# A change to a kernel

A Trainium2 kernel in Tile for eight cores. Each change is traced through the code before it is run; then its result is given, and at the end why.

## The inputs

From the reference program:

~~~python
kernel_name = 'mk_decoder_preln_d1_seqx_r4_62aa09'
~~~

The reference program's inputs, by name, type and shape, before any split over the cores:

~~~text
x: bfloat16 [16, 256, 512]
ctx_2048: bfloat16 [16, 256, 512]
L0_attn_w_down_q: bfloat16 [384, 512]
L0_attn_b_down_q: bfloat16 [384]
L0_attn_w_up_q: bfloat16 [512, 384]
L0_attn_b_up_q: bfloat16 [512]
L0_attn_w_down_kv: bfloat16 [128, 512]
L0_attn_b_down_kv: bfloat16 [128]
L0_attn_w_up_k: bfloat16 [512, 128]
L0_attn_b_up_k: bfloat16 [512]
L0_attn_w_up_v: bfloat16 [512, 128]
L0_attn_b_up_v: bfloat16 [512]
L0_attn_wq_r: bfloat16 [512, 384]
L0_attn_bq_r: bfloat16 [512]
L0_attn_wk_r: bfloat16 [512, 128]
L0_attn_bk_r: bfloat16 [512]
L0_attn_wo: bfloat16 [512, 512]
L0_attn_bo: bfloat16 [512]
L0_xattn_ssm_kernel: bfloat16 [32, 512]
L0_xattn_D: bfloat16 [32]
L0_ffn_router_w: bfloat16 [512, 16]
L0_ffn_gate_w: bfloat16 [16, 512, 192]
L0_ffn_up_w: bfloat16 [16, 512, 192]
L0_ffn_down_w: bfloat16 [16, 192, 512]
~~~

## The kernel

This version passes the check below. Parts that the changes do not touch are left out, as marked.

~~~python
import numpy as np
from contextlib import ExitStack
import concourse.bass as bass
import concourse.tile as tile
from concourse import mybir
from concourse.libnrt import PhysicalAddress, logical_to_physical_core_id
from concourse.replica_groups import get_dma_mask_from_physical
F32 = mybir.dt.float32
F32R = mybir.dt.float32r
BF = mybir.dt.bfloat16
I32 = mybir.dt.int32
U32 = mybir.dt.uint32
AF = mybir.ActivationFunctionType
ALU = mybir.AluOpType
AX = mybir.AxisListType
P = 128
D = 512
NT = 4
NE = 16
FF = 192
CAP = 256
SL = 64
ROW = 258
BIG = 1 << 20
def input_shard_spec():
    b = ("core_a", "core_b", "hbm")
    return {"x": (b, None, None), "ctx_2048": (b, None, None)}
def _rope_tables():
    exps = np.arange(0, 4, 2, dtype=np.float64)
    tn = (1.0 / (10000.0**exps / 512.0)).astype(np.float32)
    ang = np.outer(np.arange(256, dtype=np.float32), tn).astype(np.float32).astype(np.float64)
    cos, sin = np.cos(ang), np.sin(ang)
    tab = np.zeros((64, 256), np.float32)
    for f in range(4):
        i = f // 2
        tab[f] = cos[:, i] - 1.0
        tab[32 + f] = (-sin[:, i]) if f % 2 == 0 else sin[:, i]
    return tab
def kernel(tc, ins, outs):
    import ml_dtypes
    nc = tc.nc
    out = outs[0]
    PE, V, A, G, S = nc.tensor, nc.vector, nc.scalar, nc.gpsimd, nc.sync
    eye = np.eye(P, dtype=np.float32)
    sel = np.zeros((P, P), np.float32)
    psel = np.zeros((P, P), np.float32)
    for c in range(4):
        sel[c, c] = 1.0
        sel[32 + c, c] = 1.0
        psel[c, c] = 1.0
        psel[c ^ 1, 32 + c] = 1.0
    upper = np.triu(np.ones((P, P), np.float32), 1)
    s4 = np.zeros((P, 4), np.float32)
    for j in range(4):
        for g in range(4):
            s4[32 * j + g, g] = 1.0
    iota16 = np.tile(np.arange(NE, dtype=np.float32), (P, 1))
    cst = np.concatenate([eye, psel, sel, upper, s4, iota16, iota16 * CAP], axis=1)
    NC = cst.shape[1]
    cdram = nc.inline_tensor(np.ascontiguousarray(cst.astype(ml_dtypes.bfloat16)), name="consts")
    rdram = nc.inline_tensor(_rope_tables(), name="ropetab")
    tokid = np.full((P, 9), BIG, np.int32)
    for t in range(NT):
        for k in range(2):
            tokid[:, 2 * t + k] = k * 256 + (t % 2) * P + np.arange(P)
    tdram = nc.inline_tensor(tokid, name="tokid")
    kscr = nc.dram_tensor("kscr", [32, 640], BF)
    xd = [nc.dram_tensor(f"xdisp{b}", [NE * CAP, ROW], F32) for b in range(2)]
    rd = [nc.dram_tensor(f"rret{b}", [512, D], BF) for b in range(2)]
    scat = {}
    def scatter(key, *a, **kw):
        ins_ = G.indirect_dma_start(*a, **kw)
        for o in scat.setdefault(key, []):
            tc.declare_no_dep(ins_.ins, o.ins, reason="distinct rows")
        scat[key].append(ins_)
    es = ExitStack()
    pc = es.enter_context(tc.tile_pool(name="pc", bufs=1))
    pw = es.enter_context(tc.tile_pool(name="pw", bufs=2))
    ar = es.enter_context(tc.tile_pool(name="arena", bufs=1))
    ph = {"es": None}
    def phase(nb, ns=0):
        if ph["es"] is not None:
            ph["es"].close()
        e_ = ph["es"] = ExitStack()
        n = ph["n"] = ph.get("n", 0) + 1
        def pool(kind, bufs):
            return e_.enter_context(
                tc.tile_pool(name=f"{kind}{n}", bufs=bufs, space=bass.MemoryType.PSUM, reuse_waits="tile")
            )
        ph["pp"] = pool("pp", nb)
        if ns:
            ph["s"] = pool("ps", ns)
    def bank(dt=F32, shape=(P, 512)):
        return ph["pp"].tile(list(shape), dt, name="bank", tag="bank")
    def sbank():
        return ph["s"].tile([P, 2, 512], F32, name="s_", tag="s_")
    phase(8)
    R1, R2, R3 = 0, 74 * 1024, 120 * 1024
    cur = {}
    def at(region, shape, dt, name, off=None, bufs=1):
        n = int(np.prod(shape[1:])) * mybir.dt.size(dt)
        if off is not None:
            cur[region] = off
        o = cur.get(region, 0)
        cur[region] = o + -(-n // 32) * 32 * bufs
        return ar.tile(list(shape), dt, name=name, tag=name, offset=region + o, bufs=bufs)
    A.preload_act_table_set("natural_log_exp_and_others")
    xb = at(R1, (P, NT, D), BF, "xb")
    xv = ins["x"][:, :, :].rearrange("b (s p) d -> p (b s) d", p=P)
    S.dma_start(xb[:, 0:2, :], xv[:, 0:2, :])
    C = pc.tile([P, NC], BF, name="C")
    A.dma_start(C[:], cdram[:, :])
    S.dma_start(xb[:, 2:4, :], xv[:, 2:4, :])
    eyeB, pselB, selB, upB = C[:, 0:128], C[:, 128:256], C[:, 256:384], C[:, 384:512]
    W = {}
    def load_nat(name, rows, cols, region=R1):
        t = at(region, (P, rows // P, cols), BF, "n_" + name)
        S.dma_start(t[:], ins["L0_attn_" + name][:, :].rearrange("(r p) c -> p r c", p=P))
        W[name] = t
    load_nat("w_down_q", 384, 512)
    load_nat("w_down_kv", 128, 512)
    kn = at(R1, (32, 640), BF, "kn")
    G.memset(kn[:], 0.0)
    S.dma_start(kn[:, 127:639], ins["L0_xattn_ssm_kernel"][:, :])
    dn = pc.tile([32, 1], BF, name="dn")
    S.dma_start(dn[:], ins["L0_xattn_D"][:].rearrange("(p o) -> p o", o=1))
    cx = at(R1, (P, NT, D), BF, "cx")
    S.dma_start(cx[:], ins["ctx_2048"][:, :, :].rearrange("b (s p) d -> p (b s) d", p=P))
    bT = at(R1, (24, P), BF, "bT")
    r0 = 0
    for name, n in (("b_down_q", 3), ("b_down_kv", 1), ("b_up_q", 4), ("bq_r", 4), ("b_up_k", 4), ("bk_r", 4), ("b_up_v", 4)):
        S.dma_start(bT[r0 : r0 + n, :], ins["L0_attn_" + name][:].rearrange("(r p) -> r p", p=P))
        r0 += n
    load_nat("w_up_k", 512, 128)
    load_nat("wk_r", 512, 128)
    load_nat("w_up_q", 512, 384)
    load_nat("wq_r", 512, 384)
    tab = at(R1, (64, 256), F32, "tab")
    S.dma_start(tab[:], rdram[:, :])
    brow = at(R1, (1, D), BF, "brow")
    S.dma_start(brow[:], ins["L0_attn_bo"][:].rearrange("(o d) -> o d", o=1))
    load_nat("w_up_v", 512, 128)
    tok = pc.tile([P, 9], I32, name="tok")
    S.dma_start(tok[:], tdram[:, :])
    rwB = pc.tile([P, 4, NE], BF, name="rwB")
    S.dma_start(rwB[:], ins["L0_ffn_router_w"][:, :].rearrange("(k p) e -> p k e", p=P))
    load_nat("wo", 512, 512)
    epsT = pc.tile([P, 1], F32, name="epsT")
    V.memset(epsT[:], 1e-5)
    oneB = pc.tile([P, P], BF, name="oneB")
    V.memset(oneB[:], 1.0)
    eyeF = pc.tile([P, P], F32, name="eyeF")
    V.tensor_copy(eyeF[:], eyeB)
    io16 = pc.tile([P, 2 * NE], F32, name="io16")
    G.tensor_copy(io16[:], C[:, 516 : 516 + 2 * NE])
    ioC = io16[:, NE : 2 * NE]
    selR = at(R1, (P, P), F32R, "selR")
    G.tensor_copy(selR[:], selB)
    seltR = at(R2, (P, 4, P), F32R, "seltR")
    for g in range(4):
        G.tensor_copy(seltR[:, g, :], C[:, 512 + g : 513 + g].to_broadcast([P, P]))
    rw = pc.tile([P, 4, NE], F32R, name="rw")
    G.tensor_copy(rw[:], rwB[:])
    nhalf = pc.tile([P, 1], F32, name="nhalf")
    V.memset(nhalf[:], -0.5)
    def ln_stats(src, pool=False):
        st = pw.tile([P, 6], F32, name="st", tag="st", bufs=4)
        V.bn_stats(st[:], src)
        mv = pw.tile([P, 2], F32, name="mv", tag="mv", bufs=4)
        V.bn_aggr(mv[:], st[:])
        rs = pw.tile([P, 2], F32, name="rs", tag="rs", bufs=4)
        if pool:
            G.tensor_scalar(rs[:, 1:2], mv[:, 1:2], 1e-5, None, op0=ALU.add)
            G.tensor_tensor(rs[:, 0:1], rs[:, 1:2], nhalf[:], op=ALU.pow)
            return mv[:, 0:1], rs[:, 0:1]
        A.activation(rs[:, 1:2], mv[:, 1:2], AF.Ln, bias=epsT[:, 0:1])
        A.activation(rs[:, 0:1], rs[:, 1:2], AF.Exp, scale=-0.5)
        return mv[:, 0:1], rs[:, 0:1]
    xnT = at(R1, (P, 4, 512), F32R, "xnT")
    mvs = pc.tile([P, NT, 2], F32, name="mvs")
    rss = pc.tile([P, 2, NT], F32, name="rss")
    for t0 in range(0, NT, 2):
        for t in range(t0, t0 + 2):
            st = pw.tile([P, 6], F32, name="st", tag="st", bufs=4)
# ... lines 185 to 188 left out
    for t in range(NT):
        mean, rstd = mvs[:, t, 0:1], rss[:, 0, t : t + 1]
        xn = at(R1, (P, D), F32, "xn", bufs=2) if t == 0 else ar.tile([P, D], F32, name="xn", tag="xn", bufs=2, offset=xn_off)
        if t == 0:
            xn_off = R1 + cur[R1] - 2 * 2048
        V.tensor_scalar(xn[:], xb[:, t, :], mean, rstd, op0=ALU.subtract, op1=ALU.mult)
        tp = bank()
# ... lines 196 to 198 left out
    evi = [0]
    def evac(dst, src):
        evi[0] += 1
        if evi[0] % 2:
            V.tensor_copy(dst, src)
        else:
            A.copy(dst, src)
    def wtrans(names, cblks, rblks, dt, name, region=R1):
        T = at(region, (P, cblks, rblks * P), dt, name)
# ... lines 208 to 220 left out
    def wrope(n, cblks, name):
        T = at(R1, (P, cblks, P), F32R, name)
        b_ = bank()
        for cb in range(cblks):
            PE.matmul(b_[:, P * cb : P * cb + P], lhsT=W[n][:, 0, P * cb : P * cb + P], rhs=pselB, start=True, stop=True)
        evac(T[:].rearrange("p a b -> p (a b)"), b_[:, : cblks * P])
        return T
    WdqT = wtrans(["w_down_q"], 4, 3, F32R, "WdqT")
    WdkvT = wtrans(["w_down_kv"], 4, 1, F32R, "WdkvT")
    bP = pc.tile([P, 24], F32, name="bP")
# ... lines 231 to 234 left out
    bq = pc.tile([P, 4], F32, name="bq")
    V.tensor_add(bq[:], bP[:, 4:8], bP[:, 8:12])
    bk = pc.tile([P, 4], F32, name="bk")
    V.tensor_add(bk[:], bP[:, 12:16], bP[:, 16:20])
    brB = pc.tile([P, 2], BF, name="brB")
# ... lines 240 to 243 left out
    rb = pc.tile([P, 2], F32, name="rb")
# ... lines 245 to 251 left out
    for t in range(NT):
        b, hh = t // 2, t % 2
        cr = ar.tile([P, D], BF, name="cr", tag="cr", bufs=2, offset=R1 + cr_off)
        G.tensor_copy(cr[:], cx[:, t, ::-1])
        tb = bank(BF, (P, 4, 16, 8))
# ... lines 257 to 262 left out
    Toff = cur[R3]
    cur[R3] += 3 * 4096
    kvoff = cur[R3]
    cur[R3] += 3 * 5120
    conv_state = {}
    def conv_load(hq):
        T = ar.tile([P, 4, 512], BF, name="T", tag="T", bufs=3, offset=R3 + Toff)
        S.dma_start(T[:], bass.AP(kscr, 640 * 4 * hq, [[1, P], [640, 4], [1, 512]]))
        conv_state[("T", hq)] = T
    def conv_kv(ho, eng):
        kv = ar.tile([P, 4, 8, 2, 5, 8], BF, name="kv", tag="kv", bufs=3, offset=R3 + kvoff)
        c8 = cw[:, :, 8 * ho : 8 * ho + 8, :, :].rearrange("p m h b i -> p m (h b) i")
        for d in range(5):
            eng.tensor_mul(
                kv[:, :, :, :, d, :].rearrange("p m h b i -> p m (h b) i"), c8[:, :, :, 0:8], c8[:, :, :, d : d + 8]
            )
        conv_state[("kv", ho)] = kv
# ... lines 280 to 291 left out
        dst = y[:, :, h, :, :].rearrange("p l b c -> p l (b c)")
# ... lines 293 to 316 left out
    rt = ar.tile([64, 2, 512], F32R, name="rt", tag="rt", offset=xn_off)
    def up(WT, WrT, src, nk, bias, rbc, ri, name):
        T = at(R2, (P, 4, 512), F32R, name)
# ... lines 320 to 355 left out
    bvB = pc.tile([P, 4], BF, name="bvB")
# ... lines 357 to 360 left out
    crow = pc.tile([1, D], F32R, name="crow")
    V.tensor_add(crow[:], b_[0:1, :], brow[:])
    oneR = pc.tile([1, P], F32R, name="oneR")
    V.tensor_copy(oneR[:], oneB[0:1, :])
    x1 = pc.tile([P, NT, D], F32, name="x1")
# ... lines 366 to 375 left out
    def att_scores(b, g):
        sb = [bank() for j in range(4)]
        for qh in range(2):
            for j in range(4):
                PE.matmul(
                    sb[j][:, 256 * qh : 256 * qh + 256],
                    lhsT=qT[32 * j : 32 * j + 32, g, 256 * b + P * qh : 256 * b + P * qh + P],
                    rhs=kT[32 * j : 32 * j + 32, g, 256 * b : 256 * b + 256],
                    start=True,
                    stop=True,
                )
        for j in range(4):
            V.reduce_max(
                mx[:, b, :, 32 * j + g],
                sb[j][:].rearrange("p (q k) -> p q k", q=2),
                axis=AX.X,
            )
    def att_max(b):
        b_ = bank()
        for qh in range(2):
            PE.transpose(b_[:, P * qh : P * qh + P], mx[:, b, qh, :], eyeF[:])
        A.mul(nm[:, 256 * b : 256 * b + 256], b_[:, :256], -1.0)
    def att_exp(b, g):
        pT = ar.tile([P, 4, 2, 256], BF, name="pT", tag="pT", bufs=3, offset=pToff)
# ... lines 400 to 422 left out
    def att_pv(b, g, pT):
        o_ = bank()
        for den in range(2):
            for kb in range(2):
                for j in range(4):
                    h = 4 * g + j
                    PE.matmul(
                        o_[32 * j : 32 * j + 32, 256 * den : 256 * den + 256],
                        lhsT=oneB[:, 0:32] if den else vS[:, 2 * b + kb, 32 * h : 32 * h + 32],
                        rhs=pT[:, j, kb, :],
                        start=(kb == 0),
                        stop=(kb == 1),
                    )
        rc = pw.tile([P, 256], F32, name="rc", tag="rc")
        A.activation(rc[:], o_[:, 256:512], AF.Ln)
        A.activation(rc[:], rc[:], AF.Exp, scale=-1.0)
        V.tensor_mul(aT[:, g, 256 * b : 256 * b + 256], o_[:, 0:256], rc[:])
    qw = pc.tile([P, 4, NT, 16, 12], BF, name="qw")
    st8 = {}
    def stA(t):
        b_ = bank()
        for g in range(4):
            PE.matmul(b_[:], lhsT=aT[:, g, P * t : P * t + P], rhs=woT[:, g, :], start=(g == 0), stop=False)
        PE.matmul(b_[:], lhsT=oneR[:], rhs=crow[:], start=False, stop=True)
        V.tensor_add(x1[:, t, :], b_[:], x1[:, t, :])
        mean, rstd = ln_stats(x1[:, t, :], t >= 2)
        qx = pw.tile([P, D], BF, name="qx", tag="qx")
        V.tensor_scalar(qx[:], x1[:, t, :], mean, rstd, op0=ALU.subtract, op1=ALU.mult)
        st8[t] = qx
    def stB(t):
        qx = st8[t]
        tb = bank(BF, (P, 4, 16, 8))
        for k in range(4):
            PE.transpose(tb[:, k, :, :].rearrange("p a b -> p (a b)"), qx[:, P * k : P * k + P], eyeB)
        A.copy(qw[:, :, t, :, 0:8], tb[:])
        A.copy(qw[:, :, t, :, 8:12], tb[:, :, :, 0:4])
    x2 = x1
    def stC(t):
        b, hh = t // 2, t % 2
        hs = slice(16 * hh, 16 * hh + 16)
        pr = ar.tile([P, 8, 4, 16, 8], BF, name="pr", tag="pr", bufs=2, offset=R1 + 49152)
        yy = y[:, :, hs, b, :].rearrange("p l h (d i) -> p d l h i", d=5)
# ... lines 465 to 467 left out
        for d in range(1, 4):
            V.tensor_mul(pr[:, 4 + d, :, :, d:8], yy[:, d, :, :, 0 : 8 - d], q_[:, :, :, 0 : 8 - d])
            V.tensor_mul(pr[:, 4 + d, :, :, 0:d], yy[:, d, :, :, 8 - d : 8], q_[:, :, :, 8 - d : 8])
        b_ = st8[t] = bank()
        for i in range(8):
            for lb in range(4):
                PE.matmul(
                    b_[:, P * lb : P * lb + P],
                    lhsT=pr[:, i, lb, :, :].rearrange("p h i -> p (h i)"),
                    rhs=eyeB,
                    start=(i == 0 and lb == 0),
                    stop=(i == 7),
                    skip_group_check=True,
                )
    masks = pc.tile([P, NT, NE], BF, name="masks")
    frs = {}
    def stE(t):
        V.tensor_add(x2[:, t, :], st8[t][:], x1[:, t, :])
        mean, rstd = ln_stats(x2[:, t, :], True)
        f = ar.tile([P, D], F32, name="f", tag="f", bufs=2, offset=R3 + Toff)
        V.tensor_scalar(f[:], x2[:, t, :], mean, rstd, op0=ALU.subtract, op1=ALU.mult)
        fr = [pc.tile([P, ROW], F32, name=f"fr{t}{k}") for k in range(2)]
        for k in range(2):
            G.tensor_copy(fr[k][:].bitcast(I32)[:, 256:257], tok[:, 2 * t + k : 2 * t + k + 1])
            G.tensor_copy(fr[k][:].bitcast(BF)[:, 0:D], f[:])
        st8[t] = (f, fr)
    def stF(t):
        f, fr = st8[t]
        tp = bank()
        for k in range(4):
            PE.transpose(tp[:, P * k : P * k + P], f[:, P * k : P * k + P], eyeF[:])
        fT = ar.tile([P, 4, P], F32R, name="fT", tag="fT", bufs=2, offset=R3 + Toff + 4096)
        A.copy(fT[:], tp[:].rearrange("p (k c) -> p k c", k=4))
        lg = bank(F32, (P, NE))
        for k in range(4):
            PE.matmul(lg[:], lhsT=fT[:, k, :], rhs=rw[:, k, :], start=(k == 0), stop=(k == 3))
        L = lg
        m8 = pw.tile([P, 8], F32, name="m8", tag="m8")
        i8 = pw.tile([P, 8], U32, name="i8", tag="i8")
        V.max(m8[:], L[:])
        V.max_index(i8[:], m8[:], L[:])
        i2 = pw.tile([P, 2], F32, name="i2", tag="i2")
        V.tensor_copy(i2[:], i8[:, 0:2])
        oh = pw.tile([P, 2, NE], F32, name="oh", tag="oh")
        V.tensor_tensor(
            oh[:],
            io16[:, 0:NE].rearrange("p (o e) -> p o e", o=1).to_broadcast([P, 2, NE]),
            i2[:].rearrange("p (k o) -> p k o", o=1).to_broadcast([P, 2, NE]),
            op=ALU.is_equal,
        )
        V.tensor_add(masks[:, t, :], oh[:, 0, :], oh[:, 1, :])
        dz = pw.tile([P, 2], F32, name="dz", tag="dz")
        G.tensor_sub(dz[:, 0:1], m8[:, 0:1], m8[:, 1:2])
        A.activation(dz[:, 1:2], dz[:, 0:1], AF.Tanh, scale=0.5)
        G.tensor_scalar(fr[0][:][:, 257:258], dz[:, 1:2], 0.5, 0.5, op0=ALU.mult, op1=ALU.add)
        G.tensor_scalar(fr[1][:][:, 257:258], dz[:, 1:2], -0.5, 0.5, op0=ALU.mult, op1=ALU.add)
        st8[t] = (oh, fr)
    def stG(t):
        oh, fr = st8[t]
        po = bank(F32, (P, NE))
        t0 = t - t % 2
        if t % 2:
            PE.matmul(po[:], lhsT=oneB[:], rhs=masks[:, t0, :], start=True, stop=False)
        PE.matmul(po[:], lhsT=upB, rhs=masks[:, t, :], start=(t == t0), stop=True)
        pe = pw.tile([P, NE], F32, name="pe", tag="pe")
        V.tensor_add(pe[:], po[:], ioC)
        sl = pw.tile([P, 2], F32, name="sl", tag="sl")
        ju = pw.tile([P, 2, NE], F32, name="ju", tag="ju")
        si = pc.tile([P, 2], I32, name=f"si{t}")
        V.tensor_mul(ju[:], oh[:], pe[:].rearrange("p (o e) -> p o e", o=1).to_broadcast([P, 2, NE]))
        V.reduce_sum(sl[:], ju[:], axis=AX.X)
        V.tensor_copy(si[:], sl[:])
        frs[t] = (fr, si)
        dispatch(t, f"x{t // 2}")
    def dispatch(t, key):
        fr, si = frs[t]
        for k in range(2):
            scatter(
                key,
                out=xd[t // 2][:, :],
                out_offset=bass.IndirectOffsetOnAxis(ap=si[:, k : k + 1], axis=0),
                in_=fr[k][:],
                in_offset=None,
            )
    gu = at(R1, (P, 2, NE, 4 * FF), BF, "gu", off=0)
    def load_gu(e4):
        es_ = slice(2 * e4, 2 * e4 + 2)
        S.dma_start(gu[:, 0, es_, :], ins["L0_ffn_gate_w"][es_, :, :].rearrange("e (p k) f -> p e (k f)", k=4))
        S.dma_start(gu[:, 1, es_, :], ins["L0_ffn_up_w"][es_, :, :].rearrange("e (p k) f -> p e (k f)", k=4))
    zr = pw.tile([P, ROW], F32, name="zr", bufs=1)
    G.memset(zr[:], 0.0)
    G.tensor_copy(zr[:].bitcast(I32)[:, 256:257], tok[:, 8:9])
    xdv = [xd[b][:, :].rearrange("(e r) c -> r e c", e=NE) for b in range(2)]
    zrb = zr[0:SL, :].rearrange("p (o c) -> p o c", o=1).to_broadcast([SL, NE, ROW])
    def prefill(b, q, n=2):
        for i in range(0, NE, NE // n):
            S.dma_start(xdv[b][SL * q : SL * q + SL, i : i + NE // n, :], zrb[:, i : i + NE // n, :])
    conv_kv(2, V)
    for g in range(4):
        att_scores(0, g)
        for h in range(8 * g, 8 * g + 8):
            conv_head(h, h % 2 == 0)
            if h % 4 == 3 and h < 20:
                conv_load(3 + h // 4)
        if g == 0:
            conv_kv(3, G)
    prefill(0, 0)
    prefill(1, 0)
    att_max(0)
    for e4 in range(8):
        load_gu(e4)
# ... lines 579 to 598 left out
    stC(1)
    stE(0)
    att_pv(1, 3, pTs[3])
    wz = pw.tile([P, 1], F32, name="wz", bufs=1)
    A.activation(wz[:], aT[:, 3, 256:257], AF.Silu)
    stF(0)
    stE(1)
    stA(2)
    stG(0)
    stA(3)
# ... lines 609 to 613 left out
    stC(3)
    dw = at(R2, (96, NE, 2 * D), BF, "dw", off=0)
    for e2 in range(8):
        es_ = slice(2 * e2, 2 * e2 + 2)
        S.dma_start(dw[:, es_, :], ins["L0_ffn_down_w"][es_, :, :].rearrange("e (p k) f -> p e (k f)", k=2))
    pm_off = {"xg0": R1 + 65536, "xg1": R1 + 49152}
    eoff = [R3 + kvoff]
    def et(shape, dt, name, bufs):
        if name not in pm_off:
            n = int(np.prod(shape[1:])) * mybir.dt.size(dt)
            pm_off[name] = eoff[0]
            eoff[0] += -(-n // 32) * 32 * bufs
        return ar.tile(list(shape), dt, name=name, tag=name, bufs=bufs, offset=pm_off[name])
    class Quad:
        def __init__(self, b, i, row):
            self.b, self.i, self.row = b, i, row
        def load(self, tag):
            self.xg = []
            for h in range(2):
                xg = et((P, ROW), F32, tag, NE // 2)
                for j in range(2):
                    S.dma_start(
                        xg[SL * j : SL * j + SL, :], xd[self.b][bass.ds(self.row + CAP * (2 * h + j), SL), :]
                    )
                self.xg.append(xg)
        def stage1(self):
            tb = bank(BF, (P, 2, 4, P))
            for h in range(2):
                for k in range(4):
                    PE.transpose(tb[:, h, k, :], self.xg[h][:].bitcast(BF)[:, k : D : 4], eyeB)
            self.xT = et((P, 2, 4, P), BF, "xT", 2)
            V.tensor_copy(self.xT[:], tb[:])
        def stage2(self):
            self.hh = et((P, 2, FF), BF, "hh_", 2)
            gbs = [bank(F32, (P, 2, FF)) for h in range(2)]
            for h in range(2):
                for k in range(4):
                    for j in range(2):
                        PE.matmul(
                            gbs[h][SL * j : SL * j + SL, :, :],
                            lhsT=self.xT[:, h, k, SL * j : SL * j + SL],
                            rhs=gu[:, :, 4 * self.i + 2 * h + j, FF * k : FF * k + FF],
                            start=(k == 0),
                            stop=(k == 3),
                        )
            for h in range(2):
                sg = et((P, FF), F32, "sg", 2)
                A.activation(sg[:], gbs[h][:, 0, :], AF.Silu)
                V.tensor_mul(self.hh[:, h, :], gbs[h][:, 1, :], sg[:])
        def stage3(self):
            hb = bank(BF, (96, 2, 2, P))
            for h in range(2):
                for k in range(2):
                    PE.transpose(hb[:, h, k, :], self.hh[:, h, k:FF:2], eyeB)
            self.hT = et((96, 2, 2, P), BF, "hT", 2)
            V.tensor_copy(self.hT[:], hb[:])
        def stage4(self):
            obs = [bank() for h in range(2)]
            for h in range(2):
                for k in range(2):
                    for j in range(2):
                        PE.matmul(
                            obs[h][SL * j : SL * j + SL, :],
                            lhsT=self.hT[:, h, k, SL * j : SL * j + SL],
                            rhs=dw[:, 4 * self.i + 2 * h + j, D * k : D * k + D],
                            start=(k == 0),
                            stop=(k == 1),
                        )
            for h in range(2):
                eo = et((P, D), BF, "eo", 3)
                A.mul(eo[:], obs[h][:], self.xg[h][:][:, 257:258])
                scatter(
                    f"r{self.b}",
                    out=rd[self.b][:, :],
                    out_offset=bass.IndirectOffsetOnAxis(ap=self.xg[h][:].bitcast(I32)[:, 256:257], axis=0),
                    in_=eo[:],
                    in_offset=None,
                    bounds_check=511,
                    oob_is_err=False,
                )
    NQ = NE // 4
    X = [[Quad(b, i, 4 * i * CAP) for i in range(NQ)] for b in range(2)]
    def experts(b, lo, hi):
        for i in range(lo, hi):
            if i + 3 < NQ:
                X[b][i + 3].stage1()
            if 0 <= i + 2 < NQ:
                X[b][i + 2].stage2()
            if 0 <= i + 1 < NQ:
                X[b][i + 1].stage3()
            if i >= 0:
                X[b][i].stage4()
    for x_ in X[0]:
        x_.load("xg0")
    experts(0, -3, -2)
    stE(2)
    experts(0, -2, -1)
    stE(3)
    stF(2)
    experts(0, -1, 0)
    stF(3)
    stG(2)
    experts(0, 0, 1)
    stG(3)
    for x_ in X[1]:
        x_.load("xg1")
    po = bank(F32, (P, 2, NE))
    for tt in range(NT):
        PE.matmul(po[:, tt // 2, :], lhsT=oneB[:], rhs=masks[:, tt, :], start=(tt % 2 == 0), stop=(tt % 2 == 1))
    cmax = pc.tile([P, 1], F32, name="cmax")
    V.reduce_max(cmax[:], po[:], axis=AX.XY)
    cmi = pc.tile([P, 1], I32, name="cmi")
    V.tensor_copy(cmi[:], cmax[:])
    experts(0, 1, NQ)
    cnt = nc.values_load(cmi[0:1, 0:1], min_val=0, max_val=256)
    with tc.If(cnt > SL):
        for b in range(2):
            for q in range(1, CAP // SL):
                prefill(b, q, 1)
            for t in range(2 * b, 2 * b + 2):
                dispatch(t, f"y{b}")
        for b in range(2):
            with tc.For_i(0, CAP - SL, SL) as off:
                for i in range(NQ):
                    ex = Quad(b, i, off + (4 * i * CAP + SL))
                    ex.load("xg0")
                    ex.stage1()
                    ex.stage2()
                    ex.stage3()
                    ex.stage4()
        scat.clear()
    mine = at(R3, (P, NT, D), BF, "mine", off=16 * 1024)
    every = [
        at(R3, (P, 8, D), BF, f"every{t}", off=(0, 8, 20, 28)[t] * 1024) for t in range(NT)
    ]
    r2 = at(R2, (P, 2, NT, D), BF, "r2", off=38 * 1024)
    ov = out[:, :, :].rearrange("(r b) (s p) d -> p (b s) r d", r=8, p=P)
    def combine(b):
        rv = rd[b][:, :].rearrange("(k t p) d -> p k t d", k=2, p=P)
        for t in range(2 * b, 2 * b + 2):
            S.dma_start(r2[:, :, t, :], rv[:, :, t % 2, :])
            ob = bank()
            for k in range(2):
                PE.matmul(ob[:], lhsT=eyeB, rhs=r2[:, k, t, :], start=(k == 0), stop=(k == 1))
            V.tensor_add(mine[:, t, :], ob[:], x2[:, t, :])
    with tc.collective(
        replica_groups=[list(range(8))], shared_outs=[e_[:] for e_ in every], sems=NT
    ) as cc:
        def exchange(send, recv, first=False):
            for arm in tc.SwitchCoreId([mybir.EngineType.Pool, mybir.EngineType.SP], n=128):
                r = arm.logical % 8
                root = PhysicalAddress.from_phys(
                    logical_to_physical_core_id(arm.logical - r, arm.node_id_4), node_id=arm.node_id_4
                )
                if r:
                    mask = get_dma_mask_from_physical(arm.pa.phys, root.phys)
                    for t in send:
                        cc.remote_dma(
                            every[t][:, r, :],
                            mine[:, t, :],
                            remote_sem=cc.sems[t],
                            pid=root.pnc,
                            routing_id=root.rid,
                            dma_engine_mask=mask,
                        )
                else:
                    if first:
                        cc.wait_entry_barrier(synchronizes=[e_[:] for e_ in every])
                    total = 0
                    for o in range(1, 8):
                        ph = logical_to_physical_core_id(arm.logical + o, arm.node_id_4)
                        total += bin(get_dma_mask_from_physical(ph, root.phys)).count("1")
                    for t in send:
                        S.dma_start(ov[:, t, 0, :], mine[:, t, :])
                    for t in recv:
                        cc.wait_inc(cc.sems[t], total, acquire=[every[t][:]])
                        S.dma_start(ov[:, t, 1:8, :], every[t][:, 1:8, :])
        experts(1, -3, 0)
        combine(0)
        exchange((0, 1), (0, 1), first=True)
        experts(1, 0, NQ)
        combine(1)
        exchange((2, 3), (2, 3))
    ph["es"].close()
    es.close()
~~~

## The check

Each version is built for the chip and then run in the instruction-level simulator with its race detector on. The run must end, and the outputs must be finite and agree with the reference within bounds. A version can fail by a data race, a semaphore race, a deadlock, NaN or inf, wrong values, a read of memory that it has not written, or a refusal by the build. The simulator fills memory that was never written with NaN and refuses most reads of bytes that still belong to an earlier tile. Tile gives a tile its slot at its first write; tiles of one tag take their slots in the order in which the code first writes them, while other ready work may be reordered; a deadlock over slots is found when the kernel is built. The race detector takes semaphore waits and drains, with what follows from them, as order. Queue order serves between TensorE's matmuls and transposes, except in the row-tile case below; on another engine it does not order a compute instruction's write after an earlier compute instruction's read, whatever the distance. It also counts as data races, when nothing orders them, two engines on one PSUM bank and 32-partition quadrant, reads included; two matmuls from different row tiles of one tiling mode into one bank and quadrant; and two Pool instructions in which different Q7 cores both read or both write the same 16 partitions, the cores being counted from each operand's start partition. A wait on an engine's compute instruction covers its earlier compute instructions. Most reads of SBUF or PSUM bytes last written under another tensor's name are refused, padding included.

## Change 1, to the kernel above

~~~diff
--- before.py
+++ after.py
@@ -18,10 +18,7 @@
 NT = 4
 NE = 16
 FF = 192
-CAP = 256
 SL = 64
-ROW = 258
-BIG = 1 << 20
 def input_shard_spec():
     b = ("core_a", "core_b", "hbm")
     return {"x": (b, None, None), "ctx_2048": (b, None, None)}
@@ -55,30 +52,18 @@
         for g in range(4):
             s4[32 * j + g, g] = 1.0
     iota16 = np.tile(np.arange(NE, dtype=np.float32), (P, 1))
-    cst = np.concatenate([eye, psel, sel, upper, s4, iota16, iota16 * CAP], axis=1)
+    slot = np.tile(np.repeat(np.arange(SL, dtype=np.float32) - 256.0, 4), (P, 1))
+    cst = np.concatenate([eye, psel, sel, upper, s4, iota16, slot], axis=1)
     NC = cst.shape[1]
     cdram = nc.inline_tensor(np.ascontiguousarray(cst.astype(ml_dtypes.bfloat16)), name="consts")
     rdram = nc.inline_tensor(_rope_tables(), name="ropetab")
-    tokid = np.full((P, 9), BIG, np.int32)
-    for t in range(NT):
-        for k in range(2):
-            tokid[:, 2 * t + k] = k * 256 + (t % 2) * P + np.arange(P)
-    tdram = nc.inline_tensor(tokid, name="tokid")
     kscr = nc.dram_tensor("kscr", [32, 640], BF)
-    xd = [nc.dram_tensor(f"xdisp{b}", [NE * CAP, ROW], F32) for b in range(2)]
-    rd = [nc.dram_tensor(f"rret{b}", [512, D], BF) for b in range(2)]
-    scat = {}
-    def scatter(key, *a, **kw):
-        ins_ = G.indirect_dma_start(*a, **kw)
-        for o in scat.setdefault(key, []):
-            tc.declare_no_dep(ins_.ins, o.ins, reason="distinct rows")
-        scat[key].append(ins_)
     es = ExitStack()
     pc = es.enter_context(tc.tile_pool(name="pc", bufs=1))
     pw = es.enter_context(tc.tile_pool(name="pw", bufs=2))
     ar = es.enter_context(tc.tile_pool(name="arena", bufs=1))
     ph = {"es": None}
-    def phase(nb, ns=0):
+    def phase(nb, no=0):
         if ph["es"] is not None:
             ph["es"].close()
         e_ = ph["es"] = ExitStack()
@@ -88,12 +73,12 @@
                 tc.tile_pool(name=f"{kind}{n}", bufs=bufs, space=bass.MemoryType.PSUM, reuse_waits="tile")
             )
         ph["pp"] = pool("pp", nb)
-        if ns:
-            ph["s"] = pool("ps", ns)
+        if no:
+            ph["o"] = pool("po", no)
     def bank(dt=F32, shape=(P, 512)):
         return ph["pp"].tile(list(shape), dt, name="bank", tag="bank")
-    def sbank():
-        return ph["s"].tile([P, 2, 512], F32, name="s_", tag="s_")
+    def obank():
+        return ph["o"].tile([P, 512], F32, name="ob", tag="ob")
     phase(8)
     R1, R2, R3 = 0, 74 * 1024, 120 * 1024
     cur = {}
@@ -140,8 +125,6 @@
     brow = at(R1, (1, D), BF, "brow")
     S.dma_start(brow[:], ins["L0_attn_bo"][:].rearrange("(o d) -> o d", o=1))
     load_nat("w_up_v", 512, 128)
-    tok = pc.tile([P, 9], I32, name="tok")
-    S.dma_start(tok[:], tdram[:, :])
     rwB = pc.tile([P, 4, NE], BF, name="rwB")
     S.dma_start(rwB[:], ins["L0_ffn_router_w"][:, :].rearrange("(k p) e -> p k e", p=P))
     load_nat("wo", 512, 512)
@@ -151,9 +134,9 @@
     V.memset(oneB[:], 1.0)
     eyeF = pc.tile([P, P], F32, name="eyeF")
     V.tensor_copy(eyeF[:], eyeB)
-    io16 = pc.tile([P, 2 * NE], F32, name="io16")
-    G.tensor_copy(io16[:], C[:, 516 : 516 + 2 * NE])
-    ioC = io16[:, NE : 2 * NE]
+    io16 = pc.tile([P, NE], F32, name="io16")
+    G.tensor_copy(io16[:], C[:, 516 : 516 + NE])
+    slots = C[:, 516 + NE : 516 + NE + 4 * SL]
     selR = at(R1, (P, P), F32R, "selR")
     G.tensor_copy(selR[:], selB)
     seltR = at(R2, (P, 4, P), F32R, "seltR")
@@ -480,19 +463,17 @@
                     skip_group_check=True,
                 )
     masks = pc.tile([P, NT, NE], BF, name="masks")
-    frs = {}
+    fB, pms, wsel, selT, selW = {}, {}, {}, {}, {}
     def stE(t):
         V.tensor_add(x2[:, t, :], st8[t][:], x1[:, t, :])
         mean, rstd = ln_stats(x2[:, t, :], True)
         f = ar.tile([P, D], F32, name="f", tag="f", bufs=2, offset=R3 + Toff)
         V.tensor_scalar(f[:], x2[:, t, :], mean, rstd, op0=ALU.subtract, op1=ALU.mult)
-        fr = [pc.tile([P, ROW], F32, name=f"fr{t}{k}") for k in range(2)]
-        for k in range(2):
-            G.tensor_copy(fr[k][:].bitcast(I32)[:, 256:257], tok[:, 2 * t + k : 2 * t + k + 1])
-            G.tensor_copy(fr[k][:].bitcast(BF)[:, 0:D], f[:])
-        st8[t] = (f, fr)
+        fB[t] = pc.tile([P, D], BF, name=f"fB{t}")
+        G.tensor_copy(fB[t][:], f[:])
+        st8[t] = f
     def stF(t):
-        f, fr = st8[t]
+        f = st8[t]
         tp = bank()
         for k in range(4):
             PE.transpose(tp[:, P * k : P * k + P], f[:, P * k : P * k + P], eyeF[:])
@@ -511,7 +492,7 @@
         oh = pw.tile([P, 2, NE], F32, name="oh", tag="oh")
         V.tensor_tensor(
             oh[:],
-            io16[:, 0:NE].rearrange("p (o e) -> p o e", o=1).to_broadcast([P, 2, NE]),
+            io16[:].rearrange("p (o e) -> p o e", o=1).to_broadcast([P, 2, NE]),
             i2[:].rearrange("p (k o) -> p k o", o=1).to_broadcast([P, 2, NE]),
             op=ALU.is_equal,
         )
@@ -519,49 +500,44 @@
         dz = pw.tile([P, 2], F32, name="dz", tag="dz")
         G.tensor_sub(dz[:, 0:1], m8[:, 0:1], m8[:, 1:2])
         A.activation(dz[:, 1:2], dz[:, 0:1], AF.Tanh, scale=0.5)
-        G.tensor_scalar(fr[0][:][:, 257:258], dz[:, 1:2], 0.5, 0.5, op0=ALU.mult, op1=ALU.add)
-        G.tensor_scalar(fr[1][:][:, 257:258], dz[:, 1:2], -0.5, 0.5, op0=ALU.mult, op1=ALU.add)
-        st8[t] = (oh, fr)
+        wt = pw.tile([P, 2], F32, name="wt", tag="wt")
+        G.tensor_scalar(wt[:, 0:1], dz[:, 1:2], 0.5, 0.5, op0=ALU.mult, op1=ALU.add)
+        G.tensor_scalar(wt[:, 1:2], dz[:, 1:2], -0.5, 0.5, op0=ALU.mult, op1=ALU.add)
+        ju = pw.tile([P, 2, NE], F32, name="ju", tag="ju")
+        G.tensor_mul(ju[:], oh[:], wt[:].rearrange("p (k o) -> p k o", o=1).to_broadcast([P, 2, NE]))
+        wsel[t] = pc.tile([P, NE], BF, name=f"wsel{t}")
+        G.tensor_add(wsel[t][:], ju[:, 0, :], ju[:, 1, :])
     def stG(t):
-        oh, fr = st8[t]
         po = bank(F32, (P, NE))
         t0 = t - t % 2
         if t % 2:
             PE.matmul(po[:], lhsT=oneB[:], rhs=masks[:, t0, :], start=True, stop=False)
         PE.matmul(po[:], lhsT=upB, rhs=masks[:, t, :], start=(t == t0), stop=True)
-        pe = pw.tile([P, NE], F32, name="pe", tag="pe")
-        V.tensor_add(pe[:], po[:], ioC)
-        sl = pw.tile([P, 2], F32, name="sl", tag="sl")
-        ju = pw.tile([P, 2, NE], F32, name="ju", tag="ju")
-        si = pc.tile([P, 2], I32, name=f"si{t}")
-        V.tensor_mul(ju[:], oh[:], pe[:].rearrange("p (o e) -> p o e", o=1).to_broadcast([P, 2, NE]))
-        V.reduce_sum(sl[:], ju[:], axis=AX.X)
-        V.tensor_copy(si[:], sl[:])
-        frs[t] = (fr, si)
-        dispatch(t, f"x{t // 2}")
-    def dispatch(t, key):
-        fr, si = frs[t]
-        for k in range(2):
-            scatter(
-                key,
-                out=xd[t // 2][:, :],
-                out_offset=bass.IndirectOffsetOnAxis(ap=si[:, k : k + 1], axis=0),
-                in_=fr[k][:],
-                in_offset=None,
-            )
+        pms[t] = pc.tile([P, NE], BF, name=f"pm{t}")
+        V.scalar_tensor_tensor(pms[t][:], masks[:, t, :], -256.0, po[:], op0=ALU.mult, op1=ALU.add)
+        selT[t] = select(ar.tile([P, 4, SL, 4], BF, name="selT", tag="selT", bufs=4, offset=R1 + 65536), pms[t], slots)
+    def over_c(v):
+        return v.rearrange("p (i o e) -> p i o e", i=4, o=1).to_broadcast([P, 4, SL, 4])
+    def select(dst, pm, slots_):
+        V.tensor_tensor(
+            dst[:],
+            over_c(pm[:]),
+            slots_.rearrange("p (o c e) -> p o c e", o=1, e=4).to_broadcast([P, 4, SL, 4]),
+            op=ALU.is_equal,
+        )
+        return dst
+    def weigh(dst, sel_, t):
+        V.tensor_mul(dst[:], sel_[:], over_c(wsel[t][:]))
+        return dst
+    def stH(t):
+        selW[t] = weigh(
+            ar.tile([P, 4, SL, 4], BF, name="selW", tag="selW", bufs=4, offset=R2 + 38 * 1024), selT[t], t
+        )
     gu = at(R1, (P, 2, NE, 4 * FF), BF, "gu", off=0)
     def load_gu(e4):
         es_ = slice(2 * e4, 2 * e4 + 2)
         S.dma_start(gu[:, 0, es_, :], ins["L0_ffn_gate_w"][es_, :, :].rearrange("e (p k) f -> p e (k f)", k=4))
         S.dma_start(gu[:, 1, es_, :], ins["L0_ffn_up_w"][es_, :, :].rearrange("e (p k) f -> p e (k f)", k=4))
-    zr = pw.tile([P, ROW], F32, name="zr", bufs=1)
-    G.memset(zr[:], 0.0)
-    G.tensor_copy(zr[:].bitcast(I32)[:, 256:257], tok[:, 8:9])
-    xdv = [xd[b][:, :].rearrange("(e r) c -> r e c", e=NE) for b in range(2)]
-    zrb = zr[0:SL, :].rearrange("p (o c) -> p o c", o=1).to_broadcast([SL, NE, ROW])
-    def prefill(b, q, n=2):
-        for i in range(0, NE, NE // n):
-            S.dma_start(xdv[b][SL * q : SL * q + SL, i : i + NE // n, :], zrb[:, i : i + NE // n, :])
     conv_kv(2, V)
     for g in range(4):
         att_scores(0, g)
@@ -571,8 +547,6 @@
                 conv_load(3 + h // 4)
         if g == 0:
             conv_kv(3, G)
-    prefill(0, 0)
-    prefill(1, 0)
     att_max(0)
     for e4 in range(8):
         load_gu(e4)
@@ -601,8 +575,9 @@
     att_pv(1, 3, pTs[3])
     wz = pw.tile([P, 1], F32, name="wz", bufs=1)
     A.activation(wz[:], aT[:, 3, 256:257], AF.Silu)
+    stE(1)
+    phase(6, 2)
     stF(0)
-    stE(1)
     stA(2)
     stG(0)
     stA(3)
@@ -616,57 +591,68 @@
     for e2 in range(8):
         es_ = slice(2 * e2, 2 * e2 + 2)
         S.dma_start(dw[:, es_, :], ins["L0_ffn_down_w"][es_, :, :].rearrange("e (p k) f -> p e (k f)", k=2))
-    pm_off = {"xg0": R1 + 65536, "xg1": R1 + 49152}
-    eoff = [R3 + kvoff]
-    def et(shape, dt, name, bufs):
-        if name not in pm_off:
-            n = int(np.prod(shape[1:])) * mybir.dt.size(dt)
-            pm_off[name] = eoff[0]
-            eoff[0] += -(-n // 32) * 32 * bufs
-        return ar.tile(list(shape), dt, name=name, tag=name, bufs=bufs, offset=pm_off[name])
+    eoff = [R3 + kvoff, R1 + 49152]
     class Quad:
-        def __init__(self, b, i, row):
-            self.b, self.i, self.row = b, i, row
-        def load(self, tag):
-            self.xg = []
-            for h in range(2):
-                xg = et((P, ROW), F32, tag, NE // 2)
-                for j in range(2):
-                    S.dma_start(
-                        xg[SL * j : SL * j + SL, :], xd[self.b][bass.ds(self.row + CAP * (2 * h + j), SL), :]
-                    )
-                self.xg.append(xg)
+        offs = {}
+        def __init__(self, b, i, sel_, wsel_, extra=False):
+            self.b, self.i, self.sel, self.wsel, self.x = b, i, sel_, wsel_, extra
+        def et(self, shape, dt, name, bufs):
+            if self.x:
+                name, bufs = "x_" + name, 1
+            if name not in self.offs:
+                n = int(np.prod(shape[1:])) * mybir.dt.size(dt)
+                self.offs[name] = eoff[self.x]
+                eoff[self.x] += -(-n // 32) * 32 * bufs
+            return ar.tile(list(shape), dt, name=name, tag=name, bufs=bufs, offset=self.offs[name])
         def stage1(self):
-            tb = bank(BF, (P, 2, 4, P))
-            for h in range(2):
-                for k in range(4):
-                    PE.transpose(tb[:, h, k, :], self.xg[h][:].bitcast(BF)[:, k : D : 4], eyeB)
-            self.xT = et((P, 2, 4, P), BF, "xT", 2)
-            V.tensor_copy(self.xT[:], tb[:])
+            self.xT = self.et((P, 4, 4, SL), BF, "xT", 4)
+            for kk in range(2):
+                xb_ = bank(F32, (P, 2, 4 * SL))
+                for k in range(2):
+                    for t in range(2):
+                        PE.matmul(
+                            xb_[:, k, :],
+                            lhsT=fB[2 * self.b + t][:, 2 * kk + k : D : 4],
+                            rhs=self.sel[t][:, self.i, :, :].rearrange("p c e -> p (c e)"),
+                            start=(t == 0),
+                            stop=(t == 1),
+                        )
+                (V.tensor_copy, A.copy)[kk](
+                    self.xT[:, 2 * kk : 2 * kk + 2, :, :], xb_[:].rearrange("p k (c e) -> p k e c", e=4)
+                )
         def stage2(self):
-            self.hh = et((P, 2, FF), BF, "hh_", 2)
+            self.hh = self.et((P, 2, FF), BF, "hh_", 2)
             gbs = [bank(F32, (P, 2, FF)) for h in range(2)]
             for h in range(2):
                 for k in range(4):
                     for j in range(2):
                         PE.matmul(
                             gbs[h][SL * j : SL * j + SL, :, :],
-                            lhsT=self.xT[:, h, k, SL * j : SL * j + SL],
+                            lhsT=self.xT[:, k, 2 * h + j, :],
                             rhs=gu[:, :, 4 * self.i + 2 * h + j, FF * k : FF * k + FF],
                             start=(k == 0),
                             stop=(k == 3),
                         )
             for h in range(2):
-                sg = et((P, FF), F32, "sg", 2)
+                sg = self.et((P, FF), F32, "sg", 2)
                 A.activation(sg[:], gbs[h][:, 0, :], AF.Silu)
                 V.tensor_mul(self.hh[:, h, :], gbs[h][:, 1, :], sg[:])
         def stage3(self):
-            hb = bank(BF, (96, 2, 2, P))
+            tb = bank(BF, (P, 2, 2, 2, P))
+            for h in range(2):
+                for t in range(2):
+                    PE.transpose(
+                        tb[:, 1, h, t, :],
+                        self.wsel[t][:, self.i, :, 2 * h : 2 * h + 2].rearrange("p c e -> p e c"),
+                        eyeB,
+                    )
             for h in range(2):
                 for k in range(2):
-                    PE.transpose(hb[:, h, k, :], self.hh[:, h, k:FF:2], eyeB)
-            self.hT = et((96, 2, 2, P), BF, "hT", 2)
-            V.tensor_copy(self.hT[:], hb[:])
+                    PE.transpose(tb[0:96, 0, h, k, :], self.hh[:, h, k:FF:2], eyeB)
+            self.hT = self.et((96, 2, 2, P), BF, "hT", 2)
+            self.sR = self.et((P, 2, 2, P), BF, "sR", 2)
+            V.tensor_copy(self.hT[:], tb[0:96, 0])
+            V.tensor_copy(self.sR[:], tb[:, 1])
         def stage4(self):
             obs = [bank() for h in range(2)]
             for h in range(2):
@@ -679,44 +665,54 @@
                             start=(k == 0),
                             stop=(k == 1),
                         )
+            self.eo = self.et((P, 2, D), BF, "eo", 2)
             for h in range(2):
-                eo = et((P, D), BF, "eo", 3)
-                A.mul(eo[:], obs[h][:], self.xg[h][:][:, 257:258])
-                scatter(
-                    f"r{self.b}",
-                    out=rd[self.b][:, :],
-                    out_offset=bass.IndirectOffsetOnAxis(ap=self.xg[h][:].bitcast(I32)[:, 256:257], axis=0),
-                    in_=eo[:],
-                    in_offset=None,
-                    bounds_check=511,
-                    oob_is_err=False,
-                )
+                A.copy(self.eo[:, h, :], obs[h][:])
+        def stage5(self, ob, first, last):
+            for h in range(2):
+                for t in range(2):
+                    PE.matmul(
+                        ob[t][:],
+                        lhsT=self.sR[:, h, t, :],
+                        rhs=self.eo[:, h, :],
+                        start=(first and h == 0),
+                        stop=(last and h == 1),
+                    )
+    Quad.offs["eo"] = R1 + 49152
+    eoff[1] += 4096
     NQ = NE // 4
-    X = [[Quad(b, i, 4 * i * CAP) for i in range(NQ)] for b in range(2)]
+    X = {}
+    obs_ = {}
     def experts(b, lo, hi):
+        if b not in X:
+            X[b] = [Quad(b, i, (selT[2 * b], selT[2 * b + 1]), (selW[2 * b], selW[2 * b + 1])) for i in range(NQ)]
         for i in range(lo, hi):
-            if i + 3 < NQ:
-                X[b][i + 3].stage1()
+            if 0 <= i + 4 < NQ:
+                X[b][i + 4].stage1()
+            if 0 <= i + 3 < NQ:
+                X[b][i + 3].stage2()
             if 0 <= i + 2 < NQ:
-                X[b][i + 2].stage2()
+                X[b][i + 2].stage3()
             if 0 <= i + 1 < NQ:
-                X[b][i + 1].stage3()
+                X[b][i + 1].stage4()
             if i >= 0:
-                X[b][i].stage4()
-    for x_ in X[0]:
-        x_.load("xg0")
+                if i == 0:
+                    obs_[b] = [obank(), obank()]
+                X[b][i].stage5(obs_[b], i == 0, i == NQ - 1)
+    stH(0)
+    stH(1)
+    experts(0, -4, -3)
+    stE(2)
     experts(0, -3, -2)
-    stE(2)
-    experts(0, -2, -1)
     stE(3)
     stF(2)
-    experts(0, -1, 0)
+    experts(0, -2, -1)
     stF(3)
     stG(2)
-    experts(0, 0, 1)
+    experts(0, -1, 0)
     stG(3)
-    for x_ in X[1]:
-        x_.load("xg1")
+    stH(2)
+    stH(3)
     po = bank(F32, (P, 2, NE))
     for tt in range(NT):
         PE.matmul(po[:, tt // 2, :], lhsT=oneB[:], rhs=masks[:, tt, :], start=(tt % 2 == 0), stop=(tt % 2 == 1))
@@ -724,38 +720,42 @@
     V.reduce_max(cmax[:], po[:], axis=AX.XY)
     cmi = pc.tile([P, 1], I32, name="cmi")
     V.tensor_copy(cmi[:], cmax[:])
-    experts(0, 1, NQ)
+    experts(0, 0, NQ)
     cnt = nc.values_load(cmi[0:1, 0:1], min_val=0, max_val=256)
     with tc.If(cnt > SL):
-        for b in range(2):
-            for q in range(1, CAP // SL):
-                prefill(b, q, 1)
-            for t in range(2 * b, 2 * b + 2):
-                dispatch(t, f"y{b}")
-        for b in range(2):
-            with tc.For_i(0, CAP - SL, SL) as off:
+        sl_ = pc.tile([P, 4 * SL], BF, name="sl_")
+        V.tensor_copy(sl_[:], slots)
+        with tc.For_i(0, 256 - SL, SL):
+            V.tensor_scalar(sl_[:], sl_[:], float(SL), None, op0=ALU.add)
+            for b in range(2):
+                sel_, wsel_ = [], []
+                for t in range(2):
+                    o_ = R3 + Toff + 2048 * t
+                    sel_.append(
+                        select(ar.tile([P, 4, SL, 4], BF, name=f"x_s{t}", tag=f"x_s{t}", offset=o_), pms[2 * b + t], sl_[:])
+                    )
+                    o_ += 4096
+                    wsel_.append(
+                        weigh(ar.tile([P, 4, SL, 4], BF, name=f"x_w{t}", tag=f"x_w{t}", offset=o_), sel_[t], 2 * b + t)
+                    )
                 for i in range(NQ):
-                    ex = Quad(b, i, off + (4 * i * CAP + SL))
-                    ex.load("xg0")
+                    ex = Quad(b, i, sel_, wsel_, True)
                     ex.stage1()
                     ex.stage2()
                     ex.stage3()
                     ex.stage4()
-        scat.clear()
+                    ob = [bank(), bank()]
+                    ex.stage5(ob, True, True)
+                    for t in range(2):
+                        V.tensor_add(x2[:, 2 * b + t, :], x2[:, 2 * b + t, :], ob[t][:])
     mine = at(R3, (P, NT, D), BF, "mine", off=16 * 1024)
     every = [
         at(R3, (P, 8, D), BF, f"every{t}", off=(0, 8, 20, 28)[t] * 1024) for t in range(NT)
     ]
-    r2 = at(R2, (P, 2, NT, D), BF, "r2", off=38 * 1024)
     ov = out[:, :, :].rearrange("(r b) (s p) d -> p (b s) r d", r=8, p=P)
     def combine(b):
-        rv = rd[b][:, :].rearrange("(k t p) d -> p k t d", k=2, p=P)
-        for t in range(2 * b, 2 * b + 2):
-            S.dma_start(r2[:, :, t, :], rv[:, :, t % 2, :])
-            ob = bank()
-            for k in range(2):
-                PE.matmul(ob[:], lhsT=eyeB, rhs=r2[:, k, t, :], start=(k == 0), stop=(k == 1))
-            V.tensor_add(mine[:, t, :], ob[:], x2[:, t, :])
+        for t in range(2):
+            V.tensor_add(mine[:, 2 * b + t, :], obs_[b][t][:], x2[:, 2 * b + t, :])
     with tc.collective(
         replica_groups=[list(range(8))], shared_outs=[e_[:] for e_ in every], sems=NT
     ) as cc:
@@ -788,10 +788,10 @@
                     for t in recv:
                         cc.wait_inc(cc.sems[t], total, acquire=[every[t][:]])
                         S.dma_start(ov[:, t, 1:8, :], every[t][:, 1:8, :])
-        experts(1, -3, 0)
+        experts(1, -4, -2)
         combine(0)
         exchange((0, 1), (0, 1), first=True)
-        experts(1, 0, NQ)
+        experts(1, -2, NQ)
         combine(1)
         exchange((2, 3), (2, 3))
     ph["es"].close()
~~~

### Trace

1. Hunks in order.
   - Constants: `CAP`, `ROW` and `BIG` go; `iota16 * CAP` becomes a 256-column `slot`.
   - `tokid`, `xd`, `rd`, `scatter`, `tok` and `zr`/`prefill` go.
   - `phase(nb, no)` gains a `po` PSUM pool with tag `ob`; `sbank` goes.
   - `io16` shrinks; `slots` is a view of `C`.
   - `stE`/`stF`/`stG` write `fB`, `wsel`, `pms`, `selT` (R1+65536, 4 slots); `stH` writes `selW` (R2+38K, 4 slots).
   - `stE(1)` moves ahead of `stF(0)`, with `phase(6, 2)` between.
   - `Quad`: gather by matmul, new tile `sR`, `eo` now (P, 2, D), new `stage5` accumulating in `ob`; the pipeline is one stage deeper.
   - Overflow branch rebuilt with `sl_`, `x_*` tiles; adds into `x2`.
   - `combine` reads `obs_` directly; `experts(1, ...)` is split at -2.

2. Constants. Columns are 4·128 + 4 = 516, then 16, then `slot` at 532..788, which is `C[:, 516 + NE : 516 + NE + 4 * SL]`. Values run -256..-193, each repeated four times. bf16 holds eight significant bits, so integers of magnitude up to 256 are exact.

3. Can an unrouted token match a slot? `pms` is `mask * -256 + po`. A routed token of rank r gives r-256, an unrouted one gives 0..255. The first window is -256..-193, so r = 0..63 match c = r. In the overflow loop `For_i(0, 192, 64)` makes three trips; `sl_` becomes -192..-129, -128..-65, -64..-1. It never reaches 0, so only routed tokens match, and each rank matches exactly once across the four windows.

4. Layout of the selection. `over_c` turns 16 experts into (i=4, o=1, e=4), broadcast over c; `slots` has c, e with e innermost. So `sel[p,i,c,e]` concerns expert 4i+e. `stage1` multiplies `fB[:, 2*kk+k : D : 4]` (features 4p+k, the `(p k)` order of `gu`) by 256 columns and gets (c e). The evacuation `p k (c e) -> p k e c` fills `xT[:, k, e, c]`; `stage2` reads e = 2h+j with 64 slots at partitions 64j. Consistent.

5. Does the shared bank in `stage1` lose a sum? `xb_` is 2·256·4 = 2048 bytes, one bank. k=0 runs start, stop, then k=1 starts. The Trainium skill's PSUM page says the first matmul of a group clears the bits and not the data, so the finished k=0 half stays.

6. `stage3`: `tb` is 8·128·2 = 2048 bytes. The weighted selection is read as `p e c`, 2·64 columns, so its transposed rows are 64e+c, matching `hh` and `eo` rows 64j+c. `hT` reads rows 0..95, which the FF/2 = 96-column transposes wrote. All of `sR` and `tb[:, 1]` is written. The operand has two non-mergeable free dimensions (steps 1 and 4), legal as step/count pairs within the encoding; no printed check of the builder's `transpose` can be seen refusing it.

7. `stage5`: `ob[t]` sums i=0..3, h=0..1; start only at i=0,h=0 and stop at i=3,h=1. Each t has its own bank, so the interleaved groups never clear each other's bits. In the overflow branch both flags are true per quad and `x2` takes the sum by `V.tensor_add`. Only one PSUM input there.

8. Does `sR` with two slots deadlock? First trips: i=-2 writes `sR`(0), i=-1 writes `sR`(1). At i=0 the code writes `sR`(2) in `stage3` before `stage5`(0) reads `sR`(0). So the copy to `sR`(2) needs `stage5`(0) first. What does `stage5`(0) need? `sR`(0), `eo`(0) made by `stage4`(0) at i=-1, and `obs_[0]`, two free `ob` slots. None depends on `sR`(2). Banks meanwhile: `gbs`(3) two, `tb`(2) one, `obs`(1) two, five of six, and `gbs` drains through ScalarE and VectorE. Independent ready work may move ahead, so `stage5`(0) can issue and release the slot. i=1 repeats this with `sR`(3) and `stage5`(1); at i=2 and 3 there is no `stage3`. There is a reordering demand but no cycle.

9. Other slots. `eo`(2) is written at i=1, after `stage5`(0) at i=0. `hT`(2) follows `stage4`(0). `xT` has four. `x_*` tags have one slot, but each quad runs all five stages before the next.

10. `phase(6, 2)`: do old banks survive it? `st8[0]` and `st8[1]` are consumed by `stE(0)` and the moved `stE(1)`, both before. `stF(0)` reads `f` from SBUF. `st8[2]`, `st8[3]` come after. Six plus two is eight banks. The lines after `stA(3)` are partly left out and are not guessed at.
    From `stC(3)` to `stE(3)`, bank requests are two for `stage1`(0), two for `stage1`(1), two for `stage2`(0); `stE(3)` itself waits only on `st8[3]`, so it frees its bank without them.

11. Space. kv area: `xT` 2048·4 = 8192, `hh_` 1536, `sg` 1536, `hT` 2048, `sR` 2048; total 15360 = 3·5120, exactly the reservation. R1+49152: `eo` 4096, then 2048+768+768+1024+1024+2048 = 7680, ending at 60928, below 65536. `selT` ends at 73728, below 75776. `selW` runs 38K..46K, the end of R2; `dw` ends at 32K. `x_s`, `x_w` take 8192 of T's 12288. The removed `fr`, `zr` exceed the four 1024-byte `fB` tiles.

12. Does early `selT` clobber a live R1 tile? It is first written at `stG(0)`, before `stA(3)`, where earlier the area was first written after `stC(3)`. Which tiles lie there is left out. The arena gives bytes only after an earlier overlapping tile is released, and `stA(3)` does not depend on `selT`, so the effect would be a wait.

13. New operands. `scalar_tensor_tensor` has one PSUM input (`po`). GpSimd works only on `oh`, `wt`, `ju`, `f`, all in SBUF and starting at partition 0, so its cores keep their partitions. Names read: `wsel` by `stH` after `stF`, `selW` before `X[b]` is built, `pms` before the branch.

14. Removed waits. The DRAM scatter and gather go together with their buffers, so no reader remains. `combine(0)` reads `obs_[0]` after the branch; `obs_[1]` is first written in `experts(1, -2, NQ)`, after `combine(0)`, with the two `ob` slots released by it. `every` tiles and `mine` occupy R3 0..36K; the kv base is unchanged, and the growth is only at its upper end inside its reservation.

15. Values. The weight becomes bf16 and `eo` was bf16 already; the weighted sum is in fp32. The added error is about one bf16 rounding on the expert part.

16. Weighing. No step reached a failure. The riskiest new access is the write of `sR`(2) ahead of `stage5`(0); it closes because `eo`(0) and the free `ob` banks let `stage5`(0) run without it. Residual doubt lies in the builder's handling of the two-dimensional transposed operand and the unseen R1 layout. The forecast is a pass.

Verdict before the run: it passes the check (chance of passing: 72 in 100).

### Result

The version was refused by the build.

~~~text
AssertionError: matmul: the stationary operand (lhsT) lowers to [[1024, 128], [1, 2], [4, 64]], which must be a [K, M] pattern with exactly one free dimension (got 3 dims including the partition dim); slice or rearrange lhsT so its free dims merge (the compiler back end: "RHS AP can only have one free dimension")
~~~

## Trying a fix

Step 6 found this operand but judged it legal. The message's `[[1024, 128], [1, 2], [4, 64]]` is the weighted selection in `stage3`: row 4·64·4 = 1024, two e at step 1, 64 c at step 4. As stationary operand it may have only one free dimension. Storing weighted tiles e-before-c supplies that.

~~~diff
--- before.py
+++ after.py
@@ -528,9 +528,9 @@
         return dst
     def weigh(dst, sel_, t):
-        V.tensor_mul(dst[:], sel_[:], over_c(wsel[t][:]))
+        V.tensor_mul(dst[:].rearrange("p i e c -> p i c e"), sel_[:], over_c(wsel[t][:]))
         return dst
     def stH(t):
         selW[t] = weigh(
-            ar.tile([P, 4, SL, 4], BF, name="selW", tag="selW", bufs=4, offset=R2 + 38 * 1024), selT[t], t
+            ar.tile([P, 4, 4, SL], BF, name="selW", tag="selW", bufs=4, offset=R2 + 38 * 1024), selT[t], t
         )
     gu = at(R1, (P, 2, NE, 4 * FF), BF, "gu", off=0)
@@ -644,5 +644,5 @@
                     PE.transpose(
                         tb[:, 1, h, t, :],
-                        self.wsel[t][:, self.i, :, 2 * h : 2 * h + 2].rearrange("p c e -> p e c"),
+                        self.wsel[t][:, self.i, 2 * h : 2 * h + 2, :].rearrange("p e c -> p (e c)"),
                         eyeB,
                     )
@@ -737,5 +737,5 @@
                     o_ += 4096
                     wsel_.append(
-                        weigh(ar.tile([P, 4, SL, 4], BF, name=f"x_w{t}", tag=f"x_w{t}", offset=o_), sel_[t], 2 * b + t)
+                        weigh(ar.tile([P, 4, 4, SL], BF, name=f"x_w{t}", tag=f"x_w{t}", offset=o_), sel_[t], 2 * b + t)
                     )
                 for i in range(NQ):
~~~

With e at step 64 and c at step 1, the two experts merge into one dimension of 128, and the transposed rows remain 64e+c. Both `selW` and the `x_w` tiles keep 2048 bytes, so no space total moves. The product's output has three free dimensions, as many as its broadcast input already had. The remaining risk is a fault that the refusal hid: the unseen layout around early `selT`, or a slot wait in the deeper pipeline. A pass is more likely. Chance of passing: 77 in 100.

The patched version passed the check.

The run confirms that e-before-c storage satisfies the build and that no second fault that the check finds lay behind the refusal; the patched version was not run on a chip. The patch cures the fault for the check. It adds no order, and the tiles and transposes keep their sizes and number. The `selW` and `x_w` hunks were run together. Splitting each of these transposes in `stage3` into two of 64 columns, one for each expert, would also give operands with one free dimension; that was not run.

## Why change 1 failed

The rule comes from the message: a stationary operand may have exactly one free dimension, and a transpose feeds its data as that operand. Two free dimensions merge only where the outer step equals the inner count times the inner step. Before the change, the expert path transposed only `self.xg[h][:].bitcast(BF)[:, k : D : 4]` and `self.hh[:, h, k:FF:2]`, each with one stepped dimension. The weight was a scale in `A.mul`, so no selection reached TensorE.

On a chip. The build refuses this version, so no program exists and nothing reaches a chip.

The trace in hindsight. Step 6 reached the right operand and passed it: "The operand has two non-mergeable free dimensions (steps 1 and 4), legal as step/count pairs within the encoding". A general operand encoding was taken to be the limit for the stationary operand, and the missing sight of a refusal was taken as consent. The printed code hinted otherwise: other stationary slices shown, such as `f[:, P * k : P * k + P]` and `self.hh[:, h, k:FF:2]`, have one free dimension, and `pr[:, i, lb, :, :].rearrange("p h i -> p (h i)")` is explicitly merged.

Step 8's "five of six" for the i=0 requests is right: `stage2`(3), `stage3`(2) and `stage4`(1) take 2+1+2 banks. Step 13's list "only on `oh`, `wt`, `ju`, `f`" is short: GpSimd also reads `m8`, writes and reads `dz`, and writes `fB` and `wsel`. These too are SBUF tiles used from partition 0, so its conclusion holds. Step 16 ranks the write of `sR`(2) as the riskiest access and leaves the transposed operand as residual doubt; the operand was the fault, and the patched version keeps the order of the `sR` writes.

To carry over. When a change hands a matmul or transpose a sliced and permuted stationary operand, write out its step and count pairs and check that the free dimensions merge into one; otherwise lay the tile out so that they do.
